# A change to a kernel

A Trainium2 kernel in raw Bass. Each change is traced through the code before it is run; then its result is given, and at the end why.

## The inputs

From the reference program:

~~~python
kernel_name = 'mk_vit_tower_d1_tok_img768_r4_be7ed4'
~~~

The reference program's inputs, by name, type and shape:

~~~text
x: float32 [64, 224, 224, 3]
L0_tok_W: float32 [768, 192]
L0_tok_b: float32 [192]
L0_attn_Wq: float32 [192, 192]
L0_attn_Wk: float32 [192, 192]
L0_attn_Wv: float32 [192, 192]
L0_attn_Wproj: float32 [192, 192]
L0_ffn_Wr: float32 [192, 8]
L0_ffn_w1: float32 [8, 192, 768]
L0_ffn_w3: float32 [8, 192, 768]
L0_ffn_w2: float32 [8, 768, 192]
L0_ffn_s1: float32 [192, 768]
L0_ffn_s3: float32 [192, 768]
L0_ffn_s2: float32 [768, 192]
~~~

## The kernel

This version passes the check below. Parts that the changes do not touch are left out, as marked.

~~~python
from contextlib import ExitStack
import numpy as np
import concourse.bass as bass
from concourse import mybir
ALU = mybir.AluOpType
ACT = mybir.ActivationFunctionType
AX = mybir.AxisListType
F32 = mybir.dt.float32
F16 = mybir.dt.float16
U32 = mybir.dt.uint32
I32 = mybir.dt.int32
B, GRID, PATCH = 64, 14, 16
S = GRID * GRID
N = B * S
D, NH, HD = 192, 12, 16
DP = PATCH * PATCH * 3
KP = DP // 128
TP = S // 2
UT = 4 * TP
UNITS = N // UT
PER = N // 128
# ... lines 22 to 29 stand in the diff
VW = HD + 1
SCORE_SCALE = float(np.sqrt(2.0)) / 4.0
QK_SCALE = 2.0 ** 5
QW = 64
# ... lines 34 to 40 stand in the diff
LAST = FAR - HELD
PACKED = LAST + S
MASKED = LAST + NEAR
# ... lines 44 to 47 left out
class Tally:
    def __init__(self):
        self.base, self.n = 0, 0
    def step(self, ins, sem):
        self.n += 1
        ins.then_inc(sem, 1)
# ... lines 54 to 58 left out
        self.base, self.n = self.start + j * per, 0
    def leave(self, trips):
        assert self.n == self.per, (self.n, self.per)
        self.base, self.n = self.start + trips * self.per, 0
# ... lines 63 to 73 left out
NB = 2
PAIRS = 2 * NH // 2
LAG = 4
# ... lines 77 to 86 stand in the diff
        return sum(1 for p in TURNS[kind] if p % NB == pos % NB and p < before)
    earlier = {"pro": (), "first": ("pro",), "mid": ("pro", "first"), "last": ("pro", "first"),
               "end": ("pro", "first", "last")}[kind]
# ... lines 90 to 109 left out
def image_rows(ap, u, b):
    rows = ap[bass.ds(u * UT, UT), :].rearrange("(i r) d -> r i d", r=S)
# ... lines 112 to 122 left out
def turn_near(nc, out, rows, ident):
    return nc.tensor.transpose(out, rows[:, 0:128], ident)
def turn_far(nc, out, rows, ident):
    nc.tensor.transpose(out, rows[:, D - 128:D], ident)
    return nc.tensor.transpose(out[0:D - 128], rows[:, 128:D], ident)
# ... lines 128 to 132 left out
def attention(nc, dram):
    with ExitStack() as ctx:
        def sb(name, shape, dt=F32):
            return ctx.enter_context(nc.sbuf_tensor(name, shape, dt))
        def sem(name):
            return ctx.enter_context(nc.semaphore(name))
        def ps(name):
            return ctx.enter_context(nc.psum_tensor(name, [128, 512], F32))
# ... lines 141 to 147 left out
        ident = sb("ident", [128, 128])
# ... lines 149 to 164 left out
        weights = sb("weights", [128, 4, 2, PACKED])
# ... lines 166 to 171 left out
        x2 = [sb(f"x2_{s}", [128, 4, D]) for s in range(2)]
# ... lines 173 to 196 left out
        constants = ((w_tok, "w_tok"), (bias, "bias"), (w_qkv, "w_qkv"), (w_proj, "w_proj"),
                     (w_route, "w_route"), (rope, "rope"), (ident, "ident"), (causal, "causal"))
        @block.sync
        def _(sp):
# ... lines 201 to 203 left out
            def turn(kind, u, prior, slot):
# ... lines 205 to 215 left out
                        sp.dma_start(image_rows(dram["x2"], u - 1, b), tile_rows(x2[prev], b)).then_inc(rows_out[prev], 16)
                if kind in ("pro", "first", "mid"):
# ... lines 218 to 223 left out
                    for b in range(2):
                        held = v_held[prev][HELD * b:HELD * b + HELD, :, b, :]
                        part = v[prev][0:HELD].rearrange("p (i b) h d -> p i b (h d)", b=2)[:, :, b, :]
# ... lines 227 to 332 left out
            def step(ins):
                chain.step(ins, vec)
# ... lines 335 to 484 left out
        def _(pool):
# ... lines 486 to 498 left out
            def turn(kind, u, prior, slot):
                pairs, has_next, has_prev = parts_of(kind)
                for n in range(PAIRS):
                    if pairs:
                        cross(u, n, kind == "first" and n == 0)
                    if n == 3 and has_next:
                        root(0, root_number(kind, u, 0))
                    if n == 5 and has_prev:
                        root(1, root_number(kind, u, 1))
            turns(pool, turn)
        @block.tensor
        def _(pe):
# ... lines 511 to 516 left out
            def turn(kind, u, prior, slot):
                prev = 1 - slot
                pairs, has_next, has_prev = parts_of(kind)
                def room(pos):
                    before = fills(kind, u, pos) - 1
# ... lines 522 to 538 left out
                def transpose_qk(g):
                    pos = QKT[g]
                    out = halfwords(room(pos))
                    for i in range(2):
                        for t, (to, rows) in enumerate(zip(TILE_AT, TILE_ROWS)):
                            at = (2 * g + i) * 2 * QW
                            src = qk[0:rows, t].rearrange("p a x -> p (a x)")[:, at:at + 2 * QW]
# ... lines 546 to 548 left out
                for n in range(PAIRS):
# ... lines 550 to 558 left out
                    if n < 4 and has_next:
                        if n == 0:
                            pe.wait_ge(patches_in[prev], 16 * (prior + 2) if kind == "mid" else 16)
                        pos, at = TOK[n // 2], n % 2 * D
# ... lines 563 to 613 left out
            def scores(kind, u, n, qk_t):
                image, at = n // (PAIRS // 2), 2 * (n % (PAIRS // 2))
                if kind != "first" or n >= 2:
                    pe.wait_ge(copied_out, PAIRS * u + n - 1)
                first = image * S
# ... lines 619 to 633 left out
            def attend(kind, u, n, v, held):
                image, at = n // (PAIRS // 2), 2 * (n % (PAIRS // 2))
# ... lines 636 to 639 left out
                for c, head in enumerate((at, at + 1)):
# ... lines 641 to 644 left out
                    nc.tensor.matmul(out[HELD:128, 0, head, :], w[:, LAST + HELD:MASKED], near, start=True, stop=True)
                    nc.tensor.matmul(out[0:HELD, 1, head, :], w[:, MASKED:MASKED + HELD], near, start=False, stop=True)
                    nc.tensor.matmul(out[HELD:FAR, 1, head, :], w[:, MASKED + HELD:PACKED], near, start=True, stop=False)
# ... lines 648 to 654 stand in the diff
        def sb(name, shape, dt=F32):
            return ctx.enter_context(nc.sbuf_tensor(name, shape, dt))
        def sem(name):
            return ctx.enter_context(nc.semaphore(name))
        full3 = [128, E, PER]
        probs, first, second, keep, key, scratch, running, carry = (
            sb(n, full3) for n in ("probs", "first_choice", "second_choice", "keep", "key", "scratch", "running", "carry"))
        top, norm, best, w1, w2 = (sb(n, [128, PER]) for n in ("top", "norm", "best", "w1", "w2"))
        before = sb("before", [128, 128])
# ... lines 664 to 670 stand in the diff
        reached = sb("reached", [128, TRIALS, 8 * CUT], F16)
        level = sb("level", [128, 2], I32)
        levels = sb("levels", [128, E, 2], I32)
# ... lines 674 to 677 left out
        offset = ctx.enter_context(nc.psum_tensor("offset", [128, 2, 512], F32))
        (logits_in, bits_in, consts_in, entry_in, shifted, powered, vec, keyed, keys_out, keys_in, compared, totalled,
         settled, level_out, levels_in, enlarged, ranked, summed, spacer) = map(sem, (
             "logits_in", "bits_in", "route_consts_in", "entry_in", "shifted", "powered", "route_steps", "keyed", "keys_out",
# ... lines 682 to 688 stand in the diff
            for dst, src in constants:
                sp.dma_start(dst[:], dram[src]).then_inc(consts_in, 16)
            sp.dma_start(bits[:], dram["bits"]).then_inc(bits_in, 16)
            sp.dma_start(entry[:], dram["entry"]).then_inc(entry_in, 16)
# ... lines 693 to 698 left out
            sp.dma_start(dram["level"], level[:]).then_inc(level_out, 16)
            sp.wait_ge(level_out, 16)
            each = dram["level"].rearrange("(e c) x -> c e x", c=CHUNKS)[0:1]
            sp.dma_start(levels[:], each.to_broadcast([128, E, 2])).then_inc(levels_in, 16)
            sp.wait_ge(T.raw_in, 48)
        @block.scalar
        def _(act):
            act.wait_ge(shifted, 1)
            nc.scalar.activation(probs[:], probs[:], ACT.Exp).then_inc(powered, 1)
            act.wait_ge(T.raw_in, 48)
            weights_hi(nc, T, 0)
        @block.gpsimd
        def _(pool):
            n = 0
            for w_lo in T.w_lo:
                for lo in w_lo[0:2]:
                    n += 1
                    nc.gpsimd.memset(lo[D - 128:128, INNER:2 * INNER], 0.0).then_inc(enlarged, 1)
                    pool.wait_ge(enlarged, n)
            pool.wait_ge(T.weights_hi, 3)
            for raw, hi, lo, last in lower_parts(T, 0):
                nc.gpsimd.tensor_scalar(raw, raw, WEIGHT_SCALE, None, ALU.mult).then_inc(enlarged, 1)
                pool.wait_ge(enlarged, n + 1)
                ins = nc.gpsimd.tensor_tensor(lo, raw, hi, ALU.subtract).then_inc(enlarged, 1)
                pool.wait_ge(enlarged, n + 2)
                n += 2
                if last:
                    pool.sem_inc(T.weights_lo, 1)
        @block.tensor
        def _(pe):
# ... lines 729 to 737 left out
            pe.wait_ge(compared, TRIALS * ROUNDS + 1)
            total_of(0)
# ... lines 740 to 746 stand in the diff
            def step(ins):
                chain.step(ins, vec)
                dve.wait_ge(vec, chain.value)
            def tt(out, a, b, op):
                step(nc.vector.tensor_tensor(out, a, b, op))
            def ts(out, a, s1, s2, op0, op1=None):
                step(nc.vector.tensor_scalar(out, a, s1, s2, op0, op1) if op1 is not None
                     else nc.vector.tensor_scalar(out, a, s1, None, op0))
# ... lines 755 to 770 left out
            def count_from(t, op, level):
                nc.vector.tensor_scalar(reached[:, t], by_expert[:], level.bitcast(F32), None, op).then_inc(compared, 1)
            def ranks(n, src):
                nc.vector.tensor_tensor_scan(flat(running), flat(carry), flat(src), 0.0, ALU.mult, ALU.add).then_inc(ranked, 1)
# ... lines 775 to 780 stand in the diff
            nc.vector.tensor_tensor(probs[:], probs[:], per_token(top), ALU.subtract).then_inc(shifted, 1)
            dve.wait_ge(powered, 1)
            fold(norm, probs, ALU.add)
            step(nc.vector.reciprocal(norm[:], norm[:]))
            tt(probs[:], probs[:], per_token(norm), ALU.mult)
            dve.wait_ge(consts_in, 16 * len(constants))
# ... lines 787 to 798 left out
            nc.vector.scalar_tensor_tensor(key[:], scratch[:], -1.0, key[:], ALU.add, ALU.add).then_inc(keyed, 1)
# ... lines 800 to 806 left out
            with dve.Fori(0, ROUNDS) as i:
# ... lines 808 to 815 left out
                dve.sem_inc(spacer, 1)
                for t in range(TRIALS):
                    step(nc.vector.copy_predicated(level[:, 0:1], enough[:, t:t + 1], trial[:, t:t + 1]))
                    if t < TRIALS - 1:
                        dve.sem_inc(spacer, 1)
# ... lines 821 to 831 left out
            tt(place[:], room, offset[:, 0, 0:E], ALU.subtract)
            tt(running[:], running[:], per_expert(place[:]), ALU.is_le)
# ... lines 834 to 840 stand in the diff
            for c, choice in enumerate((first, second)):
# ... lines 842 to 852 stand in the diff
    pass
def ffn_weights(ctx, nc):
    def sb(name, shape, dt=F32):
# ... lines 856 to 865 stand in the diff
def ffn_units(ctx, nc, T):
    def sb(name, shape, dt=F32):
        return ctx.enter_context(nc.sbuf_tensor(f"ffn_{name}", shape, dt))
    T.tokens_near_hi = sb("tokens_near_hi", [128, ST], F16)
    T.tokens_near_lo = sb("tokens_near_lo", [128, ST], F16)
    T.tokens_far = sb("tokens_far", [128, ST], F16)
    T.silu = sb("silu", [128, 2, ST])
    T.hidden = sb("hidden", [128, 2, ST])
    T.hidden_hi = [sb(f"hidden_hi{s}", [128, MI, ST], F16) for s in range(2)]
    T.hidden_lo = [sb(f"hidden_lo{s}", [128, MI, ST], F16) for s in range(2)]
    T.gate, T.up, T.out = (
        [ctx.enter_context(nc.psum_tensor(f"ffn_{name}{b}", [128, 512], F32)) for b in range(2)]
        for name in ("gate", "up", "out"))
    (T.gated, T.silued, T.multiplied, T.hi_ready, T.lo_ready, T.out_full, T.out_used, T.tokens_hi, T.tokens_lo) = (
        ctx.enter_context(nc.semaphore(n)) for n in (
            "gated", "silued", "multiplied", "hi_ready", "lo_ready", "out_full", "out_used", "tokens_hi", "tokens_lo"))
def load_weights(sp, dram, T, e):
    for dst, src in zip(T.raw, ("w1", "w3", "w2")):
# ... lines 884 to 890 stand in the diff
    for n, parts in enumerate(((near, far), (near, far), (whole,))):
        for part in parts:
            yield T.raw[n][part], T.w_hi[ws][n][part], T.w_lo[ws][n][part], part is parts[-1]
def weights_lo(nc, T, ws):
    for raw, hi, lo, last in lower_parts(T, ws):
        ins = nc.vector.scalar_tensor_tensor(lo, raw, WEIGHT_SCALE, hi, ALU.mult, ALU.subtract)
        if last:
            ins.then_inc(T.weights_lo, 1)
def tokens_hi(nc, T, near, far, n):
    nc.scalar.activation(T.tokens_near_hi[:, 0:n], near, ACT.Copy, scale=TOKEN_SCALE).then_inc(T.tokens_hi, 1)
    nc.scalar.activation(T.tokens_far[:, 0:n], far, ACT.Copy, scale=TOKEN_SCALE).then_inc(T.tokens_hi, 1)
def tokens_lo(nc, dve, T, g, near, far, n):
    dve.wait_ge(T.tokens_hi, 2 * g + 2)
    nc.vector.scalar_tensor_tensor(T.tokens_near_lo[:, 0:n], near, TOKEN_SCALE, T.tokens_near_hi[:, 0:n],
                                   ALU.mult, ALU.subtract).then_inc(T.tokens_lo, 1)
    nc.vector.scalar_tensor_tensor(T.tokens_far[D - 128:128, 0:n], far, TOKEN_SCALE, T.tokens_far[D - 128:128, 0:n],
                                   ALU.mult, ALU.subtract).then_inc(T.tokens_lo, 1)
def tensor_unit(nc, pe, T, g, ws, n):
    pe.wait_ge(T.tokens_lo, 2 * g + 6)
    for m in range(MI):
        pe.wait_ge(T.multiplied, MI * g + m + 1)
        near = slice(m * 128, (m + 1) * 128)
        far = slice(INNER + m * 128, INNER + (m + 1) * 128)
        for out, hi, lo in ((T.gate[m % 2], T.w_hi[ws][0], T.w_lo[ws][0]), (T.up[m % 2], T.w_hi[ws][1], T.w_lo[ws][1])):
            out = out[:, 0:n]
            near_hi, near_lo, far_both = T.tokens_near_hi[:, 0:n], T.tokens_near_lo[:, 0:n], T.tokens_far[:, 0:n]
            nc.tensor.matmul(out, hi[:, near], near_hi, start=True, stop=False)
            nc.tensor.matmul(out, hi[:, near], near_lo, start=False, stop=False)
            nc.tensor.matmul(out, lo[:, near], near_hi, start=False, stop=False)
            nc.tensor.matmul(out, hi[:, far], far_both, start=False, stop=False)
            last = nc.tensor.matmul(out, lo[:, far], far_both, start=False, stop=True)
# ... lines 922 to 928 stand in the diff
        for c, (at, rows) in enumerate(tiles[n * per:(n + 1) * per]):
            out = T.out[n][0:rows, c * D:(c + 1) * D]
            for m in range(MI):
                hi, lo = T.hidden_hi[slot][:, m, at:at + rows], T.hidden_lo[slot][:, m, at:at + rows]
                nc.tensor.matmul(out, hi, w_hi[:, m, :], start=(m == 0), stop=False)
                nc.tensor.matmul(out, hi, w_lo[:, m, :], start=False, stop=False)
                last = nc.tensor.matmul(out, lo, w_hi[:, m, :], start=False, stop=(m == MI - 1))
        last.then_inc(T.out_full, 1)
def scalar_unit(nc, act, T, g, slot, n):
    def hi(m):
        act.wait_ge(T.multiplied, MI * g + m + 3)
        nc.scalar.copy(T.hidden_hi[slot][:, m, 0:n], T.hidden[:, m % 2, 0:n]).then_inc(T.hi_ready, 1)
    for m in range(MI):
        act.wait_ge(T.gated, MI * g + m + 1)
        act.wait_ge(T.multiplied, MI * g + m + 1)
        nc.scalar.activation(T.silu[:, m % 2, 0:n], T.gate[m % 2][:, 0:n], ACT.Silu,
                             scale=1.0 / (TOKEN_SCALE * WEIGHT_SCALE)).then_inc(T.silued, 1)
# ... lines 946 to 952 stand in the diff
                                ALU.subtract).then_inc(T.lo_ready, 1)
    for m in range(MI):
        dve.wait_ge(T.silued, MI * g + m + 1)
        dve.wait_ge(T.lo_ready, MI * g + m + 1)
        nc.vector.scalar_tensor_tensor(T.hidden[:, m % 2, 0:n], T.up[m % 2][:, 0:n],
                                       HIDDEN_SCALE / (TOKEN_SCALE * WEIGHT_SCALE), T.silu[:, m % 2, 0:n],
# ... lines 959 to 992 stand in the diff
        def sem(name):
            return ctx.enter_context(nc.semaphore(name))
        ffn_units(ctx, nc, T)
        x_t = [sb(f"x_t{s}", [128, 2, ST]) for s in range(2)]
        base = [sb(f"base{s}", [128, 4, D]) for s in range(2)]
        sums = [sb(f"sums{s}", [128, 4, D]) for s in range(2)]
        rows = [sb(f"tokens{s}", [128, 4, D]) for s in range(2)]
        done = [sb(f"done{s}", [128, 4, D]) for s in range(2)]
        ids = [sb(f"ids{s}", [128, 4, 2], U32) for s in range(2)]
        kept = [sb(f"kept{s}", [128, 4, 2], U32) for s in range(2)]
        ident = sb("ident2", [128, 128])
        turned = [ctx.enter_context(nc.psum_tensor(f"turned{k}", [128, 512], F32)) for k in range(2)]
# ... lines 1005 to 1019 stand in the diff
                sp.dma_start(x_t[slot][:, :, 0:n], columns(dram["x2_t"], g * ST, n)).then_inc(xt_in[slot], 16)
                sp.wait_ge(T.out_used, 2 * g)
                sp.sem_inc(load_spacer, 1)
                sp.dma_start(base[slot][:, 0:len(tiles), :], shared_rows(dram["h2"], g, tiles))\
                  .then_inc(base_in[slot], 16)
# ... lines 1025 to 1052 stand in the diff
            for t in range(PER):
                for c in range(2):
                    n = 2 * t + c
                    if t:
                        pool.wait_ge(dispatched[c], 16 * t)
                        pool.sem_inc(spacer, 1)
                    nc.gpsimd.indirect_dma_start(
                        out=dram["table"][:, :],
                        out_offset=bass.IndirectOffsetOnAxis(ap=slot_of[:, n:n + 1], axis=0),
# ... lines 1062 to 1101 stand in the diff
            pool.sem_inc(spacer, 1)
            scatter(XUNITS - 1, 1)
            pool.wait_ge(scattered[1], 64 * XUNITS // 2)
        @block.tensor
        def _(pe):
# ... lines 1107 to 1138 stand in the diff
                act.wait_ge(T.out_used, 2 * g + 4)
                act.dma_start(shared_rows(dram["out"], g, tiles), sums[slot][:, 0:len(tiles), :])\
                   .then_inc(sums_out[slot], 16)
            def split_shared(half, slot, n):
                act.wait_ge(xt_in[slot], 16 * half + 16)
                tokens_hi(nc, T, x_t[slot][:, 0, 0:n], x_t[slot][:, 1, 0:n], n)
# ... lines 1145 to 1164 stand in the diff
                elif isinstance(g, int) and g == SHARED - 2:
                    split_shared(half + 1, 0, TAIL)
                else:
# ... lines 1168 to 1191 stand in the diff
        def _(dve):
            for primed in (T.multiplied, T.lo_ready, T.out_used):
                dve.sem_inc(primed, 2)
# ... lines 1195 to 1200 stand in the diff
                tokens_lo(nc, dve, T, SHARED + v, turned[0][:, 0:XU], turned[1][D - 128:128, 0:XU], XU)
            def add(g, half, slot, tiles):
                dve.wait_ge(base_in[slot], 16 * half + 16)
                dve.wait_ge(sums_out[slot], 16 * half + 16)
                per = len(tiles) // 2
                for n in range(2):
                    dve.wait_ge(T.out_full, 2 * g + n + 1)
                    nc.vector.scalar_tensor_tensor(
                        sums[slot][:, per * n:per * n + per, :],
                        T.out[n][:, 0:per * D].rearrange("p (t d) -> p t d", t=per),
# ... lines 1211 to 1218 stand in the diff
                    split_shared(g + 1, 0, TAIL)
                else:
# ... lines 1221 to 1249 stand in the diff
    angle = np.arange(2 * NEAR, dtype=np.float32)[:, None] * freq.astype(np.float32)[None, :]
    table = np.stack([np.cos(angle), np.sin(angle)], 1).astype(np.float32) * np.float32(QK_SCALE)
    return np.ascontiguousarray(table.reshape(2, NEAR, 2, half).transpose(1, 0, 2, 3).reshape(NEAR, -1))
def causal_mask():
    last = np.arange(128)[:, None] <= HELD + np.arange(LAST)[None, :]
# ... lines 1255 to 1263 left out
def layout(x, L0_tok_W, L0_tok_b, L0_attn_Wq, L0_attn_Wk, L0_attn_Wv, L0_attn_Wproj, L0_ffn_Wr, L0_ffn_w1, L0_ffn_w3,
# ... lines 1265 to 1267 left out
    entry = np.zeros((128, PER, 2, 2), np.uint32)
    entry[..., 0] = np.arange(N).reshape(128, PER)[:, :, None]
# ... lines 1270 to 1272 left out
    return {
# ... lines 1274 to 1281 left out
        "causal": causal_mask(),
        "before": np.triu(np.ones((128, 128), np.float32), 1),
        "same": np.kron(np.eye(E, dtype=np.float32), np.ones((128 // E, 128 // E), np.float32)),
# ... lines 1285 to 1291 stand in the diff
        "w2": np.concatenate([inner_rows(w) for w in (*L0_ffn_w2, L0_ffn_s2)]),
    }
def kernel(**inputs):
    import concourse.bacc as _bacc
    from concourse.bass_utils import run_bass_kernel_spmd as _run
    arrays = layout(**{k: np.asarray(v) for k, v in inputs.items()})
    nc = _bacc.Bacc("TRN2", target_bir_lowering=False, num_devices=1)
    dram = {n: nc.dram_tensor("in_" + n, a.shape, mybir.dt.from_np(a.dtype), kind="ExternalInput").ap()
# ... lines 1300 to 1306 stand in the diff
    r = _run(nc, [{"in_" + n: a for n, a in arrays.items()}], core_ids=[0])
    return r.results[0]["out_rows"][:N].reshape(B, S, D)
~~~

## The check

Each version is built for the chip and then run in the instruction-level simulator with its race detector on. The run must end, and the outputs must be finite and agree with the reference within bounds. A version can fail by a data race, a semaphore race, a deadlock, NaN or inf, wrong values, a read of memory that it has not written, or a refusal by the build. The simulator fills memory that was never written with NaN and refuses most reads of bytes that still belong to an earlier tile.

## Change 1, to the kernel above

~~~diff
--- before.py
+++ after.py
@@ -22,8 +22,6 @@
 E, INNER = 8, 768
 MI = INNER // 128
 CAP = -(-N * 2 * 5 // (E * 4))
-SLOTS = E * CAP
-EU = CAP // UT
 KD = D // 2
 HALF = UNITS // 2
 EPS = 1e-5
@@ -34,7 +32,7 @@
 QR = 3 * HD + 1
 GUARD = 2.0 ** -14
 FLOOR = 3 * 2.0 ** -24
-assert CAP % UT == 0 and UNITS % 2 == 0
+assert UNITS % 2 == 0
 NEAR = 128
 FAR = S - NEAR
 HELD = 64
@@ -77,10 +75,9 @@
 ST = 512
 SHARED = -(-N // ST)
 TAIL = N - (SHARED - 1) * ST
-XT = 126
-XR = CAP // 8 - 3 * XT
-XU = 3 * XT + XR
-XUNITS = E * CAP // XU
+XU = 512
+XUNITS = (2 * N + E * (XU - 1)) // XU
+SLOTS = XUNITS * XU
 SPARE = XU
 def fills(kind, u, pos):
     def jobs(kind, before=99):
@@ -648,7 +645,7 @@
                     last = nc.tensor.matmul(out[HELD:FAR, 1, head, :], w[0:FAR, 0:LAST], far, start=False, stop=True)
                 last.then_inc(attended, 1)
             turns(pe, turn)
-def routing(nc, dram, slot_of, entry, T):
+def routing(nc, dram, slot_of, entry, weights_of, T):
     ROUNDS, TRIALS, CHUNKS = 15, 3, 128 // E
     CUT = N // CHUNKS // 8
     with ExitStack() as ctx:
@@ -664,7 +661,14 @@
         same = sb("same", [128, 128])
         same16 = sb("same16", [128, 128], F16)
         rank = sb("rank", [128, E])
-        base = sb("base", [128, E])
+        ones = sb("ones", [128, 128])
+        row = sb("row", [128, 1])
+        numbers = sb("numbers", [128, XUNITS])
+        ended = sb("ended", [128, XUNITS, E])
+        owner = sb("owner", [128, XUNITS])
+        rounded = sb("rounded", [128, E], I32)
+        units = sb("units", [128, E])
+        ends = sb("ends", [128, E])
         place = sb("place", [128, E])
         bits = sb("bits", [128, ROUNDS * TRIALS], I32)
         by_expert = sb("by_expert", [128, 8 * CUT])
@@ -682,7 +686,7 @@
              "keys_in", "compared", "totalled", "settled", "level_out", "levels_in", "enlarged", "ranked", "prefix_summed",
              "route_spacer"))
         block = ctx.enter_context(nc.Block())
-        constants = ((rank, "rank"), (same, "same"), (before, "before"), (base, "base"))
+        constants = ((rank, "rank"), (same, "same"), (before, "before"), (row, "row"), (numbers, "numbers"))
         @block.sync
         def _(sp):
             sp.dma_start(probs[:], dram["logits"].rearrange("e (p t) -> p e t", p=128)).then_inc(logits_in, 16)
@@ -740,7 +744,10 @@
             pe.wait_ge(consts_in, 16 * len(constants))
             for n in range(2):
                 pe.wait_ge(ranked, n + 1)
-                nc.tensor.matmul(offset[:, n, 0:E], before[:], running[:, :, PER - 1], start=True, stop=True).then_inc(summed, 1)
+                last = nc.tensor.matmul(offset[:, n, 0:E], before[:], running[:, :, PER - 1], start=True, stop=True)
+                if n:
+                    last = nc.tensor.matmul(offset[:, n, E:2 * E], ones[:], running[:, :, PER - 1], start=True, stop=True)
+                last.then_inc(summed, 1)
         @block.vector
         def _(dve):
             chain = Tally()
@@ -775,6 +782,7 @@
                 dve.wait_ge(summed, n + 1)
             step(nc.vector.memset(carry[:], 1.0))
             step(nc.vector.memset(carry[:, :, 0], 0.0))
+            step(nc.vector.memset(ones[:], 1.0))
             step(nc.vector.memset(level[:], 0))
             dve.wait_ge(logits_in, 16)
             fold(top, probs, ALU.max)
@@ -834,7 +842,13 @@
             tt(running[:], running[:], key[:], ALU.mult)
             tt(keep[:], running[:], scratch[:], ALU.add)
             ranks(1, keep)
-            tt(place[:], base[:], offset[:, 1, 0:E], ALU.add)
+            ts(rounded[:], offset[:, 1, E:2 * E], float(XU - 1), None, ALU.add)
+            ts(rounded[:], rounded[:], XU.bit_length() - 1, None, ALU.logical_shift_right)
+            step(nc.vector.tensor_copy(units[:], rounded[:]))
+            step(nc.vector.tensor_tensor_scan(ends[:], ones[:, 0:E], units[:], 0.0, ALU.mult, ALU.add))
+            tt(units[:], ends[:], units[:], ALU.subtract)
+            ts(units[:], units[:], float(XU), float(-SLOTS - 1), ALU.mult, ALU.add)
+            tt(place[:], units[:], offset[:, 1, 0:E], ALU.add)
             tt(running[:], running[:], per_expert(place[:]), ALU.add)
             tt(running[:], running[:], keep[:], ALU.mult)
             slots = slot_of[:].rearrange("p (t c) -> p t c", c=2)
@@ -842,11 +856,15 @@
                 tt(choice[:], choice[:], running[:], ALU.mult)
                 fold(best, choice, ALU.add)
                 ts(slots[:, :, c], best[:], float(SLOTS), None, ALU.add)
+            tt(ended[:], numbers[:].unsqueeze(2).to_broadcast([128, XUNITS, E]),
+               ends[:].unsqueeze(1).to_broadcast([128, XUNITS, E]), ALU.is_ge)
+            step(nc.vector.tensor_reduce(owner[:], ended[:], AX.X, ALU.add))
+            ts(owner[:], owner[:], float(E - 1), None, ALU.min)
+            ts(weights_of[:], owner[:], 128.0, row[:, 0:1], ALU.mult, ALU.add)
 TOKEN_SCALE, WEIGHT_SCALE, HIDDEN_SCALE = 2.0 ** 6, 2.0 ** 6, 2.0 ** 4
 WHOLE = tuple((t * 128, 128) for t in range(ST // 128))
 SHORT = tuple((t * 128, 128) for t in range(TAIL // 128))
-ROUTED = tuple((t * XT, XT) for t in range(3)) + ((3 * XT, XR),)
-assert TAIL == 256 and SHARED % 2 == 1 and XUNITS == 8 * E and ROUTED[-1][0] + XR == XU
+assert TAIL == 256 and SHARED % 2 == 1 and XUNITS % 2 == 0 and XU == ST
 def columns_of(tiles):
     return tiles[-1][0] + tiles[-1][1]
 class FfnTensors:
@@ -856,10 +874,12 @@
         return ctx.enter_context(nc.sbuf_tensor(f"ffn_{name}", shape, dt))
     T = FfnTensors()
     T.raw = [sb(f"raw{n}", [128, 2 * INNER]) for n in (1, 3)] + [sb("raw2", [128, MI * D])]
-    T.w_hi = [[sb(f"w{n}_hi{s}", [128, 2 * INNER], F16) for n in (1, 3)] + [sb(f"w2_hi{s}", [128, MI * D], F16)]
-              for s in range(2)]
-    T.w_lo = [[sb(f"w{n}_lo{s}", [128, 2 * INNER], F16) for n in (1, 3)] + [sb(f"w2_lo{s}", [128, MI * D], F16)]
-              for s in range(2)]
+    T.front = [sb(f"front{s}", [128, 8 * INNER], F16) for s in range(2)]
+    T.back = [sb(f"back{s}", [128, 2 * MI * D], F16) for s in range(2)]
+    parts = [[t[:, k * 2 * INNER:(k + 1) * 2 * INNER] for k in range(4)] for t in T.front]
+    backs = [[t[:, k * MI * D:(k + 1) * MI * D] for k in range(2)] for t in T.back]
+    T.w_hi = [[parts[s][0], parts[s][2], backs[s][0]] for s in range(2)]
+    T.w_lo = [[parts[s][1], parts[s][3], backs[s][1]] for s in range(2)]
     T.raw_in, T.weights_hi, T.weights_lo = (
         ctx.enter_context(nc.semaphore(n)) for n in ("raw_in", "weights_hi", "weights_lo"))
     return T
@@ -884,7 +904,7 @@
         sp.dma_start(dst[:], dram[src][bass.ds(e * 128, 128), :]).then_inc(T.raw_in, 16)
 def weights_hi(nc, T, ws):
     for raw, hi in zip(T.raw, T.w_hi[ws]):
-        nc.scalar.activation(hi[:], raw[:], ACT.Copy, scale=WEIGHT_SCALE).then_inc(T.weights_hi, 1)
+        nc.scalar.activation(hi, raw[:], ACT.Copy, scale=WEIGHT_SCALE).then_inc(T.weights_hi, 1)
 def lower_parts(T, ws):
     near, far = (slice(0, 128), slice(0, INNER)), (slice(0, D - 128), slice(INNER, 2 * INNER))
     whole = (slice(0, 128), slice(0, MI * D))
@@ -922,7 +942,7 @@
         last.then_inc(T.gated, 1)
 def tensor_out(nc, pe, T, g, slot, ws, tiles):
     pe.wait_ge(T.lo_ready, MI * g + MI + 2)
-    w_hi, w_lo = (w[ws][2][:].rearrange("p (m n) -> p m n", m=MI) for w in (T.w_hi, T.w_lo))
+    w_hi, w_lo = (w[ws][2].rearrange("p (m n) -> p m n", m=MI) for w in (T.w_hi, T.w_lo))
     per = len(tiles) // 2
     for n in range(2):
         pe.wait_ge(T.out_used, 2 * g + n + 1)
@@ -946,7 +966,7 @@
         if m:
             hi(m - 1)
     hi(MI - 1)
-def vector_unit(nc, dve, T, g, slot, n):
+def vector_unit(nc, dve, T, g, slot, n, between=None):
     def lo(m):
         dve.wait_ge(T.hi_ready, MI * g + m + 1)
         nc.vector.tensor_tensor(T.hidden_lo[slot][:, m, 0:n], T.hidden[:, m % 2, 0:n], T.hidden_hi[slot][:, m, 0:n],
@@ -959,34 +979,30 @@
                                        ALU.mult, ALU.mult).then_inc(T.multiplied, 1)
         if m:
             lo(m - 1)
+        if m == 2 and between:
+            between()
     lo(MI - 1)
 def shared_units(eng, unit):
     unit(0, 0, 0, WHOLE)
-    with eng.Fori(0, (SHARED - 3) // 2) as j:
+    with eng.Fori(0, E) as j:
+        unit(2 * j + 1, j, 1, WHOLE, j)
+        unit(2 * j + 2, j + 1, 0, WHOLE, j)
+    with eng.Fori(E, (SHARED - 3) // 2) as j:
         unit(2 * j + 1, j, 1, WHOLE)
         unit(2 * j + 2, j + 1, 0, WHOLE)
     unit(SHARED - 2, (SHARED - 3) // 2, 1, WHOLE)
     unit(SHARED - 1, (SHARED - 1) // 2, 0, SHORT)
 def expert_units(eng, unit):
-    def expert(e, ws):
-        for i in (0, 1):
-            unit(e, ws, 8 * e + i, 4 * e, i)
-        with eng.Fori(1, 3) as j:
-            unit(e, ws, 8 * e + 2 * j, 4 * e + j, 2)
-            unit(e, ws, 8 * e + 2 * j + 1, 4 * e + j, 3)
-        for i in (6, 7):
-            unit(e, ws, 8 * e + i, 4 * e + 3, i)
-    for i in range(8):
-        unit(0, 1, i, i // 2, i)
-    with eng.Fori(0, (E - 2) // 2) as pair:
-        expert(2 * pair + 1, 0)
-        expert(2 * pair + 2, 1)
-    expert(E - 1, 0)
-def opening(e, i):
-    return isinstance(e, int) and e == 0 and i == 0
-def closing(e, i, last):
-    return isinstance(e, int) and e == E - 1 and i >= last
-def ffn(nc, dram, T, slot_of, entry):
+    unit(0, 0, 0)
+    unit(1, 0, 1)
+    with eng.Fori(1, XUNITS // 2 - 1) as j:
+        unit(2 * j, j, 0)
+        unit(2 * j + 1, j, 1)
+    unit(XUNITS - 2, XUNITS // 2 - 1, 0)
+    unit(XUNITS - 1, XUNITS // 2 - 1, 1)
+def among(v, first):
+    return isinstance(v, int) and v >= first
+def ffn(nc, dram, T, slot_of, entry, weights_of):
     with ExitStack() as ctx:
         def sb(name, shape, dt=F32):
             return ctx.enter_context(nc.sbuf_tensor(name, shape, dt))
@@ -1005,15 +1021,18 @@
         xt_in, base_in, sums_out, dispatched, ids_in, rows_in, scattered = (
             [sem(f"{n}{s}") for s in range(2)] for n in (
                 "xt_in", "base_in", "sums_out", "dispatched", "ids_in", "rows_in", "scattered"))
-        ident_in, turned_full, ids_kept, spacer, load_spacer = map(sem, (
-            "ident_in", "turned_full", "ids_kept", "pool_spacer", "load_spacer"))
+        front_in, back_in = ([sem(f"{n}{s}") for s in range(2)] for n in ("front_in", "back_in"))
+        ident_in, turned_full, ids_kept, spacer, load_spacer, staged = map(sem, (
+            "ident_in", "turned_full", "ids_kept", "pool_spacer", "load_spacer", "staged"))
+        owner_set = sem("owner_set")
+        owner = [sb(f"owner{s}", [128, 1], U32) for s in range(2)]
         block = ctx.enter_context(nc.Block())
         def shared_rows(ap, g, tiles):
             return ap[bass.ds(g * ST, columns_of(tiles)), :].rearrange("(t p) d -> p t d", p=128)
         @block.sync
         def _(sp):
             sp.dma_start(ident[:], dram["ident"]).then_inc(ident_in, 16)
-            def unit(g, half, slot, tiles):
+            def unit(g, half, slot, tiles, e=None):
                 n = columns_of(tiles)
                 sp.wait_ge(T.tokens_lo, 2 * g + 2)
                 sp.sem_inc(load_spacer, 1)
@@ -1025,28 +1044,27 @@
                 if isinstance(g, int) and g == 0:
                     sp.wait_ge(T.weights_lo, 3)
                     load_weights(sp, dram, T, 0)
+                if e is not None and slot == 0:
+                    sp.wait_ge(T.weights_lo, 3 * e + 6)
+                    sp.sem_inc(load_spacer, 1)
+                    sp.dma_start(dram["front"][bass.ds(e * 128, 128), :], T.front[1][:]).then_inc(staged, 16)
+                    sp.dma_start(dram["back"][bass.ds(e * 128, 128), :], T.back[1][:]).then_inc(staged, 16)
+                    load_weights(sp, dram, T, e + 1)
             shared_units(sp, unit)
             def load_ids(v, slot):
-                for at, width in ((0, 3), (3, 1)):
-                    part = dram["table"][bass.ds(v * XU + at * XT, width * (XT if at == 0 else XR)), :]
-                    height = XT if at == 0 else XR
-                    sp.dma_start(ids[slot][0:height, at:at + width, :], part.rearrange("(p t) c -> p t c", t=width))\
-                      .then_inc(ids_in[slot], 16)
+                part = dram["table"][bass.ds(v * XU, XU), :]
+                sp.dma_start(ids[slot][:], part.rearrange("(p t) c -> p t c", p=128)).then_inc(ids_in[slot], 16)
             for s in range(2):
                 sp.wait_ge(dispatched[s], 16 * PER)
             for s in range(2):
                 load_ids(s, s)
-            def routed(e, ws, v, half, i):
-                if i == 0 and not closing(e, i, 0):
-                    sp.wait_ge(T.weights_lo, 3 * e + 6)
-                    sp.sem_inc(load_spacer, 1)
-                    load_weights(sp, dram, T, e + 1)
-                if not closing(e, i, 6):
-                    sp.wait_ge(rows_in[i % 2], 64 * half + 64)
+            def routed(v, half, slot):
+                if not among(v, XUNITS - 2):
+                    sp.wait_ge(rows_in[slot], 64 * half + 64)
                     sp.sem_inc(load_spacer, 1)
                     sp.wait_ge(ids_kept, v + 1)
                     sp.sem_inc(load_spacer, 1)
-                    load_ids(v + 2, i % 2)
+                    load_ids(v + 2, slot)
             expert_units(sp, routed)
         @block.gpsimd
         def _(pool):
@@ -1062,40 +1080,64 @@
                         in_=entry[:, 2 * n:2 * n + 2], in_offset=None, bounds_check=SLOTS - 1, oob_is_err=False)\
                       .then_inc(dispatched[c], 16)
             def gather(v, half, slot):
-                pool.wait_ge(ids_in[slot], 32 * half + 32)
+                pool.wait_ge(ids_in[slot], 16 * half + 16)
                 pool.sem_inc(spacer, 1)
-                for t, (_, height) in enumerate(ROUTED):
+                for t in range(4):
                     nc.gpsimd.indirect_dma_start(
-                        out=rows[slot][0:height, t, :], out_offset=None, in_=dram["x2"][:, :],
-                        in_offset=bass.IndirectOffsetOnAxis(ap=ids[slot][0:height, t, 0:1], axis=0),
+                        out=rows[slot][:, t, :], out_offset=None, in_=dram["x2"][:, :],
+                        in_offset=bass.IndirectOffsetOnAxis(ap=ids[slot][:, t, 0:1], axis=0),
                         bounds_check=N + SPARE - 1, oob_is_err=False).then_inc(rows_in[slot], 16)
+            def owned(v, slot):
+                nc.gpsimd.tensor_copy(owner[slot][:], weights_of[:, bass.ds(v, 1)]).then_inc(owner_set, 1)
+                pool.wait_ge(owner_set, v + 1)
+                pool.sem_inc(spacer, 1)
+            def weights(slot, src, dst, landed):
+                nc.gpsimd.indirect_dma_start(
+                    out=dst[:], out_offset=None, in_=dram[src][:, :],
+                    in_offset=bass.IndirectOffsetOnAxis(ap=owner[slot][:], axis=0),
+                    bounds_check=E * 128 - 1, oob_is_err=False).then_inc(landed, 16)
             def scatter(v, slot):
                 pool.wait_ge(T.out_used, 2 * (SHARED + v) + 4)
                 pool.sem_inc(spacer, 1)
-                for t, (_, height) in enumerate(ROUTED):
+                for t in range(4):
                     nc.gpsimd.indirect_dma_start(
                         out=dram["out"][:, :],
-                        out_offset=bass.IndirectOffsetOnAxis(ap=kept[slot][0:height, t, 0:1], axis=0),
-                        in_=done[slot][0:height, t, :], in_offset=None, bounds_check=N + SPARE - 1, oob_is_err=True,
+                        out_offset=bass.IndirectOffsetOnAxis(ap=kept[slot][:, t, 0:1], axis=0),
+                        in_=done[slot][:, t, :], in_offset=None, bounds_check=N + SPARE - 1, oob_is_err=True,
                         compute_op=ALU.add).then_inc(scattered[slot], 16)
+            pool.wait_ge(staged, 32 * E + 32)
+            pool.sem_inc(spacer, 1)
+            owned(0, 1)
+            weights(1, "front", T.front[1], front_in[1])
+            weights(1, "back", T.back[1], back_in[1])
             for s in range(2):
                 gather(s, 0, s)
-            def routed(e, ws, v, half, i):
-                slot = i % 2
-                if not (opening(e, 0) and i < 2):
+            def routed(v, half, slot):
+                if not among(v, XUNITS - 1):
+                    pool.wait_ge(T.gated, MI * (SHARED + v))
+                    pool.sem_inc(spacer, 1)
+                    if not (isinstance(v, int) and v == 0):
+                        pool.wait_ge(back_in[slot], 16 * (half + slot))
+                        pool.sem_inc(spacer, 1)
+                    owned(v + 1, slot)
+                    weights(slot, "front", T.front[slot], front_in[slot])
+                if not (isinstance(v, int) and v < 2):
                     pool.wait_ge(scattered[slot], 64 * half)
                     pool.sem_inc(spacer, 1)
-                nc.gpsimd.tensor_copy(kept[slot][0:XT, 0:3], ids[slot][0:XT, 0:3])
-                nc.gpsimd.tensor_copy(kept[slot][0:XR, 3], ids[slot][0:XR, 3]).then_inc(ids_kept, 1)
-                if not closing(e, i, 6):
+                nc.gpsimd.tensor_copy(kept[slot][:], ids[slot][:]).then_inc(ids_kept, 1)
+                if not among(v, XUNITS - 2):
                     pool.wait_ge(turned_full, v + 1)
                     pool.sem_inc(spacer, 1)
                     gather(v + 2, half + 1, slot)
-                if opening(e, 0) and i == 1:
+                if not among(v, XUNITS - 1):
+                    pool.wait_ge(T.out_full, 2 * (SHARED + v))
+                    pool.sem_inc(spacer, 1)
+                    weights(slot, "back", T.back[slot], back_in[slot])
+                if isinstance(v, int) and v == 1:
                     for s in range(2):
                         pool.wait_ge(sums_out[s], 16 * (SHARED // 2 + 2 - s))
                         pool.sem_inc(spacer, 1)
-                if not opening(e, i):
+                if not (isinstance(v, int) and v == 0):
                     scatter(v - 1, 1 - slot)
             expert_units(pool, routed)
             pool.wait_ge(scattered[0], 64 * XUNITS // 2)
@@ -1107,32 +1149,33 @@
             pe.wait_ge(ident_in, 16)
             def turn(v, half, slot):
                 pe.wait_ge(rows_in[slot], 64 * half + 64)
-                for t, (at, height) in enumerate(ROUTED):
-                    src = rows[slot][0:height, t, :]
-                    eye = ident[0:height, 0:height]
-                    turn_near(nc, turned[0][:, at:at + height], src, eye)
-                    last = turn_far(nc, turned[1][:, at:at + height], src, eye)
+                for t, (at, height) in enumerate(WHOLE):
+                    src = rows[slot][:, t, :]
+                    turn_near(nc, turned[0][:, at:at + height], src, ident[:])
+                    last = turn_far(nc, turned[1][:, at:at + height], src, ident[:])
                 last.then_inc(turned_full, 1)
-            def unit(g, half, slot, tiles):
+            def unit(g, half, slot, tiles, e=None):
                 tensor_unit(nc, pe, T, g, 0, columns_of(tiles))
                 if tiles is SHORT:
                     turn(0, 0, 0)
                 if not (isinstance(g, int) and g == 0):
                     tensor_out(nc, pe, T, g - 1, 1 - slot, 0, WHOLE)
             shared_units(pe, unit)
-            def routed(e, ws, v, half, i):
+            def back_of(v, half, slot):
+                pe.wait_ge(back_in[1 - slot], 16 * half + 16)
+                tensor_out(nc, pe, T, SHARED + v, 1 - slot, 1 - slot, WHOLE)
+            def routed(v, half, slot):
                 g = SHARED + v
-                if i == 0:
-                    pe.wait_ge(T.weights_lo, 3 * e + 6)
-                tensor_unit(nc, pe, T, g, ws, XU)
-                if not closing(e, i, 7):
-                    turn(v + 1, half + i % 2, 1 - i % 2)
-                if opening(e, i):
+                pe.wait_ge(front_in[1 - slot], 16 * half + 16)
+                tensor_unit(nc, pe, T, g, 1 - slot, XU)
+                if not among(v, XUNITS - 1):
+                    turn(v + 1, half + slot, 1 - slot)
+                if isinstance(v, int) and v == 0:
                     tensor_out(nc, pe, T, g - 1, 0, 0, SHORT)
                 else:
-                    tensor_out(nc, pe, T, g - 1, i % 2, 1 - ws if i == 0 else ws, ROUTED)
+                    back_of(v - 1, half - (1 - slot), 1 - slot)
             expert_units(pe, routed)
-            tensor_out(nc, pe, T, SHARED + XUNITS - 1, 0, 0, ROUTED)
+            back_of(XUNITS - 1, XUNITS // 2 - 1, 1)
         @block.scalar
         def _(act):
             def store(g, slot, tiles):
@@ -1145,20 +1188,20 @@
             def split(v):
                 act.wait_ge(turned_full, v + 1)
                 tokens_hi(nc, T, turned[0][:, 0:XU], turned[1][:, 0:XU], XU)
-            def put(v, half, slot, first):
-                if not first:
+            def put(v, half, slot):
+                if not (isinstance(v, int) and v < 2):
                     act.wait_ge(scattered[slot], 64 * half)
                 act.wait_ge(ids_kept, v + 1)
                 g = SHARED + v
                 for n in range(2):
                     act.wait_ge(T.out_full, 2 * g + n + 1)
-                    for c, (_, height) in enumerate(ROUTED[2 * n:2 * n + 2]):
+                    for c in range(2):
                         t = 2 * n + c
-                        last = nc.scalar.activation(done[slot][0:height, t, :], T.out[n][0:height, c * D:(c + 1) * D],
-                                                    ACT.Copy, scale=kept[slot][0:height, t, 1:2].bitcast(F32))
+                        last = nc.scalar.activation(done[slot][:, t, :], T.out[n][:, c * D:(c + 1) * D],
+                                                    ACT.Copy, scale=kept[slot][:, t, 1:2].bitcast(F32))
                     last.then_inc(T.out_used, 1)
             split_shared(0, 0, ST)
-            def unit(g, half, slot, tiles):
+            def unit(g, half, slot, tiles, e=None):
                 scalar_unit(nc, act, T, g, slot, columns_of(tiles))
                 if tiles is SHORT:
                     split(0)
@@ -1168,24 +1211,21 @@
                     split_shared(half + slot, 1 - slot, ST)
                 if not (isinstance(g, int) and g == 0):
                     store(g - 1, 1 - slot, WHOLE)
-                if isinstance(g, int) and g == SHARED - 2:
-                    act.wait_ge(T.raw_in, 96)
+                if e is not None and slot == 1:
+                    act.wait_ge(staged, 32 * e + 32)
+                    act.wait_ge(T.raw_in, 48 * e + 96)
                     weights_hi(nc, T, 1)
             shared_units(act, unit)
-            def routed(e, ws, v, half, i):
-                g = SHARED + v
-                scalar_unit(nc, act, T, g, 1 - i % 2, XU)
-                if not closing(e, i, 7):
+            def routed(v, half, slot):
+                scalar_unit(nc, act, T, SHARED + v, 1 - slot, XU)
+                if not among(v, XUNITS - 1):
                     split(v + 1)
-                if i == 1 and not closing(e, i, 0):
-                    act.wait_ge(T.raw_in, 48 * e + 144)
-                    weights_hi(nc, T, 1 - ws)
-                if opening(e, i):
-                    store(g - 1, 0, SHORT)
+                if isinstance(v, int) and v == 0:
+                    store(SHARED - 1, 0, SHORT)
                 else:
-                    put(v - 1, half - (1 - i % 2), 1 - i % 2, opening(e, 0) and i in (1, 2))
+                    put(v - 1, half - (1 - slot), 1 - slot)
             expert_units(act, routed)
-            put(XUNITS - 1, XUNITS // 2 - 1, 1, False)
+            put(XUNITS - 1, XUNITS // 2 - 1, 1)
             for s in range(2):
                 act.wait_ge(sums_out[s], 16 * (SHARED // 2 + 2 - s))
         @block.vector
@@ -1195,6 +1235,7 @@
             dve.sem_inc(T.tokens_lo, 4)
             for s in range(2):
                 dve.sem_inc(sums_out[s], 16)
+            dve.sem_inc(staged, 32)
             def split_shared(g, slot, n):
                 tokens_lo(nc, dve, T, g, x_t[slot][:, 0, 0:n], x_t[slot][D - 128:128, 1, 0:n], n)
             def split(v):
@@ -1211,8 +1252,11 @@
                         1.0 / (HIDDEN_SCALE * WEIGHT_SCALE), base[slot][:, per * n:per * n + per, :],
                         ALU.mult, ALU.add).then_inc(T.out_used, 1)
             split_shared(0, 0, ST)
-            def unit(g, half, slot, tiles):
-                vector_unit(nc, dve, T, g, slot, columns_of(tiles))
+            def unit(g, half, slot, tiles, e=None):
+                def remainders():
+                    dve.wait_ge(T.weights_hi, 3 * e + 6)
+                    weights_lo(nc, T, 1)
+                vector_unit(nc, dve, T, g, slot, columns_of(tiles), remainders if e is not None and slot == 0 else None)
                 if tiles is SHORT:
                     split(0)
                 elif isinstance(g, int) and g == SHARED - 2:
@@ -1221,29 +1265,24 @@
                     split_shared(g + 1, 1 - slot, ST)
                 if not (isinstance(g, int) and g == 0):
                     add(g - 1, half - (1 - slot), 1 - slot, WHOLE)
-                if isinstance(g, int) and g == SHARED - 2:
-                    dve.wait_ge(T.weights_hi, 6)
-                    weights_lo(nc, T, 1)
             shared_units(dve, unit)
-            def routed(e, ws, v, half, i):
+            def routed(v, half, slot):
                 g = SHARED + v
-                vector_unit(nc, dve, T, g, 1 - i % 2, XU)
-                if not closing(e, i, 7):
+                vector_unit(nc, dve, T, g, 1 - slot, XU)
+                if not among(v, XUNITS - 1):
                     split(v + 1)
-                if i == 1 and not closing(e, i, 0):
-                    dve.wait_ge(T.weights_hi, 3 * e + 9)
-                    weights_lo(nc, T, 1 - ws)
-                if opening(e, i):
+                if isinstance(v, int) and v == 0:
                     add(g - 1, SHARED // 2, 0, SHORT)
             expert_units(dve, routed)
 def build(nc, dram):
     with (nc.sbuf_tensor("slot_of", [128, PER * 2], U32) as slot_of,
-          nc.sbuf_tensor("entry", [128, PER * 2 * 2], U32) as entry):
+          nc.sbuf_tensor("entry", [128, PER * 2 * 2], U32) as entry,
+          nc.sbuf_tensor("weights_of", [128, XUNITS], U32) as weights_of):
         attention(nc, dram)
         with ExitStack() as ctx:
             T = ffn_weights(ctx, nc)
-            routing(nc, dram, slot_of, entry, T)
-            ffn(nc, dram, T, slot_of, entry)
+            routing(nc, dram, slot_of, entry, weights_of, T)
+            ffn(nc, dram, T, slot_of, entry, weights_of)
 def rope_table():
     half = HD // 2
     freq = (np.float32(1.0) / np.power(np.float32(10000.0), np.arange(half, dtype=np.float32) / np.float32(half)))
@@ -1285,7 +1324,8 @@
         "rank": np.tile(np.arange(E, 0, -1, dtype=np.float32), (128, 1)),
         "entry": entry.reshape(128, -1),
         "empty_table": empty.reshape(XUNITS + 2, -1),
-        "base": np.tile(np.arange(E, dtype=np.float32) * CAP - SLOTS - 1, (128, 1)),
+        "row": np.arange(128, dtype=np.float32)[:, None],
+        "numbers": np.tile(np.arange(XUNITS, dtype=np.float32), (128, 1)),
         "bits": np.tile((np.arange(1, 4)[None, :] << np.arange(28, -1, -2)[:, None]).reshape(-1), (128, 1)).astype(np.int32),
         "w1": np.concatenate([near_far(w) for w in (*L0_ffn_w1, L0_ffn_s1)]),
         "w3": np.concatenate([near_far(w) for w in (*L0_ffn_w3, L0_ffn_s3)]),
@@ -1300,7 +1340,7 @@
             for n, a in arrays.items()}
     for n, shape, dt in (("h2", (N, D), F32), ("x2", (N + SPARE, D), F32), ("x2_t", (2 * 128, N), F32),
                          ("table", ((XUNITS + 2) * XU, 2), U32), ("logits", (E, N), F32), ("keys", (E, N), F32),
-                         ("level", (128, 2), I32)):
+                         ("level", (128, 2), I32), ("front", (E * 128, 8 * INNER), F16), ("back", (E * 128, 2 * MI * D), F16)):
         dram[n] = nc.dram_tensor("dram_" + n, shape, dt, kind="Internal").ap()
     dram["out"] = nc.dram_tensor("out_rows", (N + SPARE, D), F32, kind="ExternalOutput").ap()
     build(nc, dram)
~~~

### Trace

1. The diff in order:
 - Constants: XU=512, XUNITS, SLOTS; XT, XR, EU and ROUTED go.
 - Routing: `ones`, `row`, `numbers`, `ended`, `owner`, `rounded`, `units`, `ends`; a second matmul into `offset` bank 1, columns 8:16; new `place`; `weights_of`.
 - Weights: `front`/`back` tiles with AP views in `w_hi`/`w_lo`.
 - Shared phase: `between` hook, a loop over E, `staged` stores to DRAM "front"/"back".
 - Routed phase: one unit loop; `front_in`, `back_in`, `owner_set`, `owner`; full 128-row tiles; one ids DMA per unit.
 - Layout and DRAM declarations follow.

2. Sizes. N=12544, E=8. XUNITS=(25088+4088)//512=56, which is even. At most 25088=49*512 choices over 8 experts need at most 49+7=56 units, so rounding fits. SLOTS=28672. SHARED=25, TAIL=256, and (SHARED-3)//2=11, so the loops cover j=0..7 and 8..10: units 1..16 and 17..22, then 23 and 24. `XU.bit_length() - 1` is 9, the right shift for 512.

3. Does the second matmul with start=True spoil the first result? The Trainium skill's PSUM page says `first_mm` clears bits, not data, and columns 0:8 hold a finished group. The increment sits on the last matmul, and matmuls complete in order. `ones` is memset by a stepped instruction long before `ranked` reaches 2. Closed.

4. Placement by hand. If kept counts are 600 and 10: +511 gives 1111 and 521; shifted by 9, 2 and 1. The scan gives ends 2 and 3, starts 0 and 2. `units*512 - 28673`, plus prefix, plus inclusive rank, plus SLOTS gives start*512+rank-1. A dropped token gets SLOTS, beyond `SLOTS - 1`, and is skipped. `numbers >= ends`, summed, gives owners 0,0,1; empty trailing units give 8, clipped to 7. `owner*128+row` is at most 1023. Is the in-place `ends - units` safe? Each element is read at its own address. `float(XU - 1)` is arithmetic; the shift takes an integer immediate on an int32 tile, and in raw-bit mode integer bits are what is needed. How the builder encodes a Python int is not printed. `consts_in` is waited on at 16*5 before any use.

5. Operand views. `hi`, `lo` are now APs; `hi[:, near]`, `lo[part]`, `.rearrange` remain legal. `front[1]` low far rows 64:128 come from the pool memset over both sets, the rest from `weights_hi` and `weights_lo`, so the store reads no unwritten byte. Column totals equal the old tiles, so SBUF growth is small.

6. Staging with e=0. `raw_in` is 48, then 96 after unit 0. ACT at the end of unit 1 waits `staged` 32 (DVE priming) and `raw_in` 96, raising `weights_hi` to 6. DVE in unit 2 at m==2 waits 6, raises `weights_lo` to 6. SP then stores both (staged 64) and reloads raw (144). e=1: ACT waits 64 and 144. e=7: weights_hi 27, staged reaches 288, which Pool waits for as `32 * E + 32`. Can a later DMA fill an earlier count? The e+1 stores need weights_lo, which needs hi, which needs the full earlier count. No.

7. Does this cycle? ACT issues the hi parts before scalar_unit 2, so DVE's m==2 wait has its producer earlier. SP waits for lo before loading x for unit 3, and DVE needs that x only after unit 2. Base for unit 2 is issued before the wait. Closed. The last load takes e=8, the shared rows, which exist since nine matrices are concatenated; nothing reads it afterwards and nothing waits for it. The raw tiles have no later user.

8. Front prefetch. Unit v uses set 1-slot, and routed(v) loads set slot for v+1, last used by v-1. v=0: wait gated 150, all shared gate/up matmuls done, so `front[0]` is free. v=3: gated 6*28 means units through 2 are done. `front_in[1]`: unit 0 wants 16 (initial load), unit 2 wants 32. `front_in[0]`: unit 1 wants 16. They match.

9. Back prefetch. `out_full` 2*(25+v) means tensor_out of v-1 finished. `back_in[0]`: unit 1 wants 16; unit 55 wants 16*28=448, loads at v=0,2,..,54 number 28. Holds.

10. `owner` overwrite. v=1 waits back_in[1] 16, v=2 back_in[0] 16, v=3 back_in[1] 32: each is the previous back load using that owner. The previous front load was waited by PE before the gated count. `owner_set` reaches v+2 at routed(v), which `owned(v + 1)` waits for. The DMA index is therefore settled before issue.

11. Could Pool and PE deadlock? Pool in routed(v) waits for PE's tensor_out(v-1). PE in routed(v) needs front(v), issued in routed(v-1); rows(v+1), same; back(v-1), issued in routed(v-2). ACT's put(v-2) needs scatter(v-4), issued in routed(v-3). At v=0, turned_full 1 comes from the SHORT unit. All producers lie earlier.

12. Ids and scatters. One ids DMA gives 16 per half; gather(2,1) waits 32. Four gathers give 64. The adding scatters: scatter(v-1) follows a wait on `scattered[slot]` 64*half, which is scatter(v-2) in full; v=2 waits 64 for scatter(0). The last one waits scattered[0] 64*28. In put(1), inside the loop, the count is 64*0 and passes harmlessly. Stores precede: sums_out 224 and 208 match 1+13 and 1+12 increments. `kept` is overwritten only after scatter(v-2) completes.

13. Turned banks hold 512 fp32, exactly one bank; turn(v+1) follows the tokens_lo wait for v. The lines filling spare rows and `empty` are left out; SPARE follows XU by name.

14. No fault was found. The riskiest access is Pool's `routed(v)` overwriting `front[slot]` and `owner[slot]` while PE or an earlier DMA still reads them; `pool.wait_ge(T.gated, MI * (SHARED + v))` and the `back_in` wait close it. Residual doubt lies in the integer shift immediate and the left-out fills. The forecast is a pass.

Verdict before the run: it passes the check (chance of passing: 77 in 100).

### Result

The version passed the check. It also gave the right result on a Trainium2 chip.

## Why change 1 passed

A near version failed with a data race:

~~~text
RaceCondition: Single-core race (core 0)
WRITE(owner0) without proper synchronization with prior op READ(owner0) that updates back_in0 to 16, but this WRITE only waited on back_in0 >= 0.
Prior Instruction I-5797 :  PL DMACopy out=[dt.float16@ffn_back0_set:[[2304, 128], [1, 2304]]] in=[dt.float16@dram_back_set:[[2304, 1024], [1, 2304]], dt.uint32@owner0_set:[[1, 128], [1, 1]], R[Pool_val_1023_5795]] queue=qPoolDynamic mode=Copy oob_is_err=False cce_op=AluOpType.bypass single_packet=False ant_dge_precooked=False  update:S[back_in0]+=16
[cut]
~~~

From that version to this one:

~~~diff
--- before.py
+++ after.py
@@ -1117,4 +1117,7 @@
                     pool.wait_ge(T.gated, MI * (SHARED + v))
                     pool.sem_inc(spacer, 1)
+                    if not (isinstance(v, int) and v == 0):
+                        pool.wait_ge(back_in[slot], 16 * (half + slot))
+                        pool.sem_inc(spacer, 1)
                     owned(v + 1, slot)
                     weights(slot, "front", T.front[slot], front_in[slot])
~~~

The tightest place is the reuse of `owner[slot]`. In Pool's `routed(v)`, `owned(v + 1, slot)` overwrites the index tile that the back gather of `routed(v - 2)` reads. The line that orders them is `pool.wait_ge(back_in[slot], 16 * (half + slot))`.

The counts fit. At v=1 it asks `back_in[1]` for 16, the opening load. At v=2 it asks `back_in[0]` for 16, the load issued at v=0. At v=3 it asks `back_in[1]` for 32.

The neighbouring waits do not cover this. At v=2, `T.gated` 162 shows only that gate/up of routed unit 1 is done, and PE waits for its back weights later, in `back_of(1, ...)`. `T.out_full` 52, waited at v=1, covers routed unit 0, which reads `back[1]`.

The near version lacks exactly this wait. Its message names WRITE(owner0) against the READ(owner0) of the DMA into `ffn_back0`, which raises `back_in0` to 16, while the write "only waited on back_in0 >= 0". That fits v=2.

The rule: a DMA's reads of its tiles, the index tile included, are known finished through its completion semaphore. The message shows this, and the Trainium skill's DMA page agrees that the full increment is the ordering a kernel author has. The near version was not run on a chip.

The trace in hindsight. The forecast was right. Step 10 decided it: it lists v=1, 2 and 3 with `back_in` 16, 16 and 32 and ties each to the previous back load using that owner, which is the near version's missing order. Recounted, these hold, as do 56 units, `staged` 288, `weights_hi` 27, `gated` 150 and 168, `back_in[0]` 448, and `sums_out` 224 and 208. Step 4 left the encoding of the integer shift to the builder, and step 13 left the spare rows and `empty` to left-out lines; the passing check and the right result on the chip settle both for this input.

To carry over. When a gather for one buffer is split into two issued at different times but sharing an index tile, check that the tile's next write is ordered after the completion of the later gather, as by a wait for its completion semaphore, since waits that free the data buffers may not cover it.
